# A change to a kernel

A Trainium2 kernel in raw Bass. Each change is traced through the code before it is run; then its result is given, and at the end why.

## The inputs

From the reference program:

~~~python
kernel_name = 'mk_gnn_resnorm_d2_gnn_r64_12c019'
_drawn_inputs = setup_inputs
def setup_inputs(seed: int=0):
    np.random.seed(seed)
    _w = jnp.asarray
    def _rec_inputs():
        import jax
        import jax.numpy as jnp
        _gk = jax.random.key(seed)
        x = 7.22e-05 + 1 * jax.random.normal(jax.random.fold_in(_gk, 1), (100000, 64), jnp.float32)
        src = jax.random.randint(jax.random.fold_in(_gk, 2), (50000,), 0, 100000, jnp.int32)
        dst = jnp.minimum((100000 * jax.random.uniform(jax.random.fold_in(_gk, 3), (50000,)) ** 2.0).astype(jnp.int32), 99999)
        _o = jnp.argsort(dst, stable=True)
        src = src[_o]
        dst = dst[_o]
        return (x, src, dst)
    x, src, dst = _rec_inputs()
    def _L0_gnn_setup():
        import jax, jax.numpy as jnp
        import numpy as np
        N = 2048
        IN_DIM = 64
        OUT_DIM = 64
        K = 6
        E = N * K
        key = jax.random.key(seed)
        k1, k2, k3, k4 = jax.random.split(key, 4)
        x = jax.random.normal(k1, (N, IN_DIM), dtype=jnp.float32)
        W = jax.random.normal(k2, (2 * IN_DIM, OUT_DIM), dtype=jnp.float32) / np.sqrt(2 * IN_DIM)
        b = jax.random.normal(k3, (OUT_DIM,), dtype=jnp.float32) * 0.01
        tgt = jnp.repeat(jnp.arange(N, dtype=jnp.int32), K)
        src = jax.random.randint(k4, (E,), 0, N, dtype=jnp.int32)
        edge_index = jnp.stack([tgt, src], axis=0)
        return {'x': x, 'W': W, 'b': b, 'edge_index': edge_index}
    _L0_gnn_all = _L0_gnn_setup()
    _L0_gnn_in = {k: v for k, v in _L0_gnn_all.items() if k in ('W', 'b')}
    del _L0_gnn_all
    def _L1_gnn_setup():
        import jax, jax.numpy as jnp
        import numpy as np
        N_NODES = 100000
        N_EDGES = 25000
        N_CHANNELS = 64
        HIDDEN_DIM = 32
        POLY_DEGREE = 5
        DEG_CLAMP = 1000000.0
        key = jax.random.key(seed)
        k1, k2, k3, k4, k5, k6 = jax.random.split(key, 6)
        x = jax.random.normal(k1, (N_NODES, N_CHANNELS), dtype=jnp.float32)
        edge_index = jax.random.randint(k2, (2, N_EDGES), 0, N_NODES, dtype=jnp.int32)
        fan1 = N_CHANNELS + 4
        W1 = jax.random.uniform(k3, (HIDDEN_DIM, fan1), jnp.float32, -1.0, 1.0) / np.sqrt(fan1)
        b1 = jax.random.uniform(k4, (HIDDEN_DIM,), jnp.float32, -1.0, 1.0) / np.sqrt(fan1)
        W2 = jax.random.uniform(k5, (POLY_DEGREE + 1, HIDDEN_DIM), jnp.float32, -1.0, 1.0) / np.sqrt(HIDDEN_DIM)
        b2 = jax.random.uniform(k6, (POLY_DEGREE + 1,), jnp.float32, -1.0, 1.0) / np.sqrt(HIDDEN_DIM)
        return {'x': x, 'edge_index': edge_index, 'W1': W1, 'b1': b1, 'W2': W2, 'b2': b2}
    _L1_gnn_all = _L1_gnn_setup()
    _L1_gnn_in = {k: v for k, v in _L1_gnn_all.items() if k in ('W1', 'b1', 'W2', 'b2')}
    del _L1_gnn_all
    return {'x': x, 'src': src, 'dst': dst, 'L0_gnn_W': _L0_gnn_in['W'], 'L0_gnn_b': _L0_gnn_in['b'], 'L1_gnn_W1': _L1_gnn_in['W1'], 'L1_gnn_b1': _L1_gnn_in['b1'], 'L1_gnn_W2': _L1_gnn_in['W2'], 'L1_gnn_b2': _L1_gnn_in['b2']}
def setup_inputs(seed=0):
    import zlib
    import numpy as np
    out = dict(_drawn_inputs(seed))
    spreads = {}
    factors = {'L0_gnn_b': 8.0}
    for name, (base, spread) in spreads.items():
        noise = np.random.default_rng([zlib.crc32(name.encode()), seed]).standard_normal(out[name].shape)
        drawn = base * np.exp(spread * noise) if base else spread * noise
        out[name] = jnp.asarray(drawn.astype(out[name].dtype))
    for name, factor in factors.items():
        out[name] = (out[name] * factor).astype(out[name].dtype)
    return out
~~~

## The kernel

This version passes the check below. Parts that the changes do not touch are left out, as marked.

~~~python
from contextlib import ExitStack, contextmanager
import concourse.bass as bass
from concourse import mybir
FP32, FP16, BF16 = mybir.dt.float32, mybir.dt.float16, mybir.dt.bfloat16
I32, U32, U8 = mybir.dt.int32, mybir.dt.uint32, mybir.dt.uint8
ALU = mybir.AluOpType
ACT = mybir.ActivationFunctionType
AX = mybir.AxisListType
ds = bass.ds
P = 128
N = 100000
C = 64
# ... lines 13 to 16 left out
NEG = -1e30
ROUND = 12582912.0
FAR = float(1 << 20)
# ... lines 20 to 23 left out
BANK = 512
ET = 392
EB = ET // 4
EARLY = 3
GT = 4
GPOS = GT * P
NG = 100
NT = NG * GT
NPOS = NG * GPOS
assert E + 2 * GPOS <= NPOS
BLK = 4
ZERO_ROW = NPOS
REC = 408 * P
REC_W = 17
FILLS = 50
FILL_W = N * C // P // FILLS
EXT = C + 2
KN = 10
# ... lines 42 to 47 left out
def semaphores(nc):
    held = []
    def sem(name):
        held.append(nc.alloc_semaphore(name))
        return held[-1]
    yield sem
    nc.clear_and_free_semaphores(held)
    nc.all_engine_barrier()
class Names:
    pass
class Chain:
    def __init__(self, eng, sem):
        self.eng, self.sem, self.n = eng, sem, 0
    def __call__(self, instruction):
        instruction.then_inc(self.sem, 1)
        self.n += 1
        self.eng.wait_ge(self.sem, self.n)
def settle(eng, k, *values):
    for v in values:
        eng.lower_val(v)
    eng.wait_ge(k.begun, 1)
    return values
def node_dma(eng, sem, dst, src):
    for a, b in zip(SPLIT, SPLIT[1:]):
        eng.dma_start(dst(a, b), src(a, b)).then_inc(sem, 16)
def build(nc, x, src, dst, W0, b0, W1, b1, W2, b2, out):
    def dram(name, shape, dt):
        return nc.dram_tensor(name, shape, dt).ap()
    d = Names()
    d.x, d.src, d.dst, d.out = x, src, dst, out
    d.W0, d.b0, d.W1, d.b1, d.W2, d.b2 = W0, b0, W1, b1, W2, b2
# ... lines 79 to 85 stand in the diff
    d.tab = [dram(f"tab{t}", [NPOS + P, C], FP32) for t in range(2)]
    with ExitStack() as keep:
        def sb(name, shape, dt=FP32):
            return keep.enter_context(nc.sbuf_tensor(name, shape, dt))
        k = Names()
        k.ident, k.upper, k.ones = sb("ident", [P, P]), sb("upper", [P, P]), sb("ones", [P, P])
# ... lines 92 to 107 stand in the diff
                mixing(nc, d, k, scope)
            with nc.sbuf_tensor("Xd", [P, NT, C], FP32) as Xd:
                k.Xd = Xd
                edge_pass(nc, d, k, "H5", gather=d.x1, store=d.tab[0], coef=5)
# ... lines 112 to 117 left out
def count_and_place(nc, d, k):
    with ExitStack() as scope:
        def sb(name, shape, dt=FP32):
            return scope.enter_context(nc.sbuf_tensor(name, shape, dt))
        sem = scope.enter_context(semaphores(nc))
# ... lines 123 to 125 left out
        pen = sb("pen", [P, BLK * P])
        mask = sb("mask", [P, GPOS])
        part = sb("part", [P, 2])
        fill = sb("fill", [P, FILL_W])
        edge_x = sb("edge_x", [P, EB, EARLY, C])
        x_at = sb("x_at", [P, ET + 8], U32)
# ... lines 132 to 137 stand in the diff
        const_ready, ids_ready, ids_blank = sem("const_ready"), sem("ids_ready"), sem("ids_blank")
# ... lines 139 to 144 stand in the diff
              nc.psum_tensor("tr_ps", [P, 4, BANK], FP32) as tr_ps, nc.Block() as block):
            @block.gpsimd
# ... lines 147 to 152 stand in the diff
                pool.memset(xpad[:, C + 1:C + 2], float(ZERO_ROW)).then_inc(init, 1)
                link(pool.memset(k.ident[:], 0.0))
                link(pool.affine_select(out=k.ident[:], in_=k.ident[:], compare_op=ALU.not_equal, fill=1.0,
                                        base=0, pattern=[[-1, P]], channel_multiplier=1))
# ... lines 157 to 159 left out
                link(pool.memset(mask[:], 1.0))
                link(pool.affine_select(out=mask[:], in_=mask[:], compare_op=ALU.is_gt, fill=0.0,
                                        base=GPOS - P, pattern=[[-1, GPOS]], channel_multiplier=1))
                pool.iota(part[:], [[-1, 2]], base=0, channel_multiplier=-2, allow_small_or_imprecise_dtypes=True)
# ... lines 164 to 169 stand in the diff
                dve.memset(ids[:], -1).then_inc(ids_blank, 1)
                link(dve.memset(rec0[:], 0.0))
                dve.memset(rec0[:, :, C:EXT], float(N)).then_inc(init, 1)
                dve.memset(x_at[:, ET:], 0)
                dve.wait_ge(ids_ready, 16 * 10)
                link(dve.tensor_copy(rows[:], ids[:]))
                link(dve.tensor_scalar(hirow[:], rows[:, 0], -(NR - 1) / 2, 1.0 / NR, ALU.add, ALU.mult))
                dve.tensor_scalar(hirow[:], hirow[:], ROUND, ROUND, ALU.add, ALU.subtract).then_inc(rows_ready, 1)
# ... lines 178 to 186 left out
                dve.tensor_scalar(pen[:], pen[:], 1.0, None, ALU.add).then_inc(keys_ready, 1)
            @block.tensor
            def _(pe):
                pe.wait_ge(const_ready, 1)
                pe.wait_ge(rows_ready, 1)
                for which in range(2):
                    for b in range(BLK):
                        last = pe.transpose(tr_ps[:, which, b * P:(b + 1) * P], rows[:, which, b, :], k.ident[:])
                    last.then_inc(tr_done, 1)
            @block.sync
            def _(sp):
                sp.wait_ge(ids_blank, 1)
                full = E // P
                for which, v in enumerate((d.src, d.dst)):
# ... lines 201 to 206 left out
                    sp.dma_start(ids[full - t:full - t + 1, which, BLK - 1, 0:E - full * P],
                                 v[full * P:E].unsqueeze(0)).then_inc(ids_ready, 16)
# ... lines 209 to 214 left out
                sp.wait_ge(rows_stored, 2 * BLK * 16)
        n_fills = 16 * (3 + FILLS)
        oh_ready, oh_used, far_done, dst_ready = (
            [sem(f"{nm}{s}") for s in range(2)] for nm in ("oh_ready", "oh_used", "far_done", "dst_ready"))
        zero_ready, counted, cch = sem("zero_ready"), sem("counted"), sem("cch")
        pref_in, pref_out = sem("pref_in"), sem("pref_out")
        at_ready, gathered, kept = ([sem(f"{nm}{s}") for s in range(2)] for nm in ("at_ready_x", "gathered_x", "kept_x"))
        with ExitStack() as inner:
            isb = lambda name, shape, dt=FP32: inner.enter_context(nc.sbuf_tensor(name, shape, dt))
# ... lines 224 to 229 left out
            at = isb("at_x", [P, 2, EARLY], U32)
# ... lines 231 to 237 left out
            block = inner.enter_context(nc.Block())
            @block.vector
            def _(dve):
# ... lines 241 to 287 left out
            def _(pool):
                with pool.Fori(0, EB // 2) as i:
                    for s in range(2):
                        again, before = settle(pool, k, i + 1, i)
                        pool.wait_ge(at_ready[s], again)
                        pool.wait_ge(kept[s], before)
                        for j in range(EARLY):
                            pool.indirect_dma_start(
                                out=rows_x[:, s, j, :], out_offset=None, in_=d.x,
                                in_offset=bass.IndirectOffsetOnAxis(ap=at[:, s, j:j + 1], axis=0),
                            ).then_inc(gathered[s], 16)
            @block.scalar
            def _(act):
                def fetch(i, s):
                    act.wait_ge(gathered[s], i * (16 * EARLY))
                    act.activation(at[:, s], x_at[:, ds(i * 8 + s * 4, EARLY)], ACT.Copy).then_inc(at_ready[s], 1)
                def dst_rows(i, u):
                    act.wait_ge(dst_ready[u], i)
                    for j in range(4):
                        last = act.activation(far[:, u, j], k.iota[:, 0:NROW], ACT.Abs, scale=-1.0,
                                              bias=hi[:, 1, ds(i * 2 + u + j * EB, 1)])
                    last.then_inc(far_done[u], 1)
                    act.wait_ge(far_done[u], i + 1)
                    act.wait_ge(oh_used[u], i)
                    act.activation(ohd[:, u], far[:, u], ACT.Relu, bias=1.0, scale=-1.0).then_inc(dst_ready[u], 1)
# ... lines 313 to 321 stand in the diff
                with act.Fori(0, EB // 2) as i:
                    for s in range(2):
                        dst_rows(i, s)
                        fetch(i + 1, s)
                        act.activation(edge_x[:, ds(i * 2 + s, 1)].rearrange("p a j c -> p (a j) c"), rows_x[:, s],
# ... lines 327 to 332 stand in the diff
                for w in range(3):
                    for h in range(2):
                        pe.matmul(cps[w][:, h, 0:NR], zero[:, 0:NP], zero[:, 0:NR], start=True, stop=True)
                with pe.Fori(0, EB // 2) as i:
# ... lines 337 to 350 left out
                pe.matmul(offps[:, 2:4], k.ones[0:NP, 0:NP], tot[:], start=True, stop=True).then_inc(pref_out, 1)
        two = lambda name: [sem(f"{name}{s}") for s in range(2)]
        rows_in, rows_used, dist_done, hiT_ready = two("rows_in"), two("rows_used"), two("dist_done"), two("hiT_ready")
        onehots, added, table_ready = two("onehots"), two("added"), two("table_ready")
        pos_ready = two("pos_ready")
        got, got_read = [sem(f"got{j}") for j in range(4)], [sem(f"got_read{j}") for j in range(4)]
        rec_ready, scattered, based = two("rec_ready"), two("scattered"), two("based")
        seeded, high_ready, low_left = sem("seeded"), two("high_ready"), two("low_left")
        late_at_ready, late_done = two("late_at_ready"), two("late_done")
        with ExitStack() as inner:
            isb = lambda name, shape, dt=FP32: inner.enter_context(nc.sbuf_tensor(name, shape, dt))
# ... lines 362 to 371 left out
            at, rank, base = isb("at", [P, 2, 4]), isb("rank", [P, 2, 4]), isb("base", [P, 2, 4])
            pos = isb("pos", [P, 2, 4], U32)
            rec = isb("rec_sb", [P, 2, 4, EXT])
            tps = [inner.enter_context(nc.psum_tensor(f"tps{s}", [NP, 2, BANK], FP32)) for s in range(2)]
            gps = [inner.enter_context(nc.psum_tensor(f"gps{j}", [P, BANK], FP32)) for j in range(4)]
            block = inner.enter_context(nc.Block())
            LAST = EB // 2 - 1
            @block.sync
            def _(sp):
                parts = d.node_max.rearrange("r f -> (r f)").rearrange("(p w) -> p w", p=P)
                sp.wait_ge(init, 4)
                for c in range(EB // 2, FILLS):
                    sp.dma_start(parts[:, c * FILL_W:(c + 1) * FILL_W], fill[:]).then_inc(fills, 16)
                with sp.Fori(0, EB // 2) as i:
                    sp.dma_start(parts[:, ds(i * FILL_W, FILL_W)], fill[:]).then_inc(fills, 16)
                    for s in range(2):
                        before, twice = settle(sp, k, i, i * 2)
                        sp.wait_ge(rows_used[s], before)
                        sp.wait_ge(dist_done[s], twice)
                        for to, of in ((hibc, d.hi_rows), (srcbc, d.src_rows)):
                            sp.dma_start(to[:, s], of[ds(i * GPOS + s * (ET // 2 * P), GPOS)].partition_broadcast(P)
                                         ).then_inc(rows_in[s], 16)
                sp.wait_ge(fills, n_fills)
            @block.vector
            def _(dve):
                def prepare(i, s):
                    dve.wait_ge(rows_in[s], i * 32 + 32)
                    for j in range(4):
                        t, n = ds(i * 4 + s * (ET // 2) + j, 1), (j + 1) * P
                        last = dve.scalar_tensor_tensor(eq[:, j, 0:n], srcbc[:, s, 0:n], recs[:, t, 1],
                                                        mask[:, GPOS - n:GPOS], ALU.is_equal, ALU.mult,
                                                        accum_out=rank[:, s, j:j + 1])
                    last.then_inc(rows_used[s], 1)
                    dve.wait_ge(added[s], i)
                    for j in range(4):
                        t = ds(i * 4 + s * (ET // 2) + j, 1)
                        dve.tensor_scalar(ohp[:, s, j], k.iota[:, 0:NROW], hi[:, 0, t], None, ALU.is_equal)
                        last = dve.tensor_scalar(ohc[:, s, j], k.iota[:], lo[:, 0, t], None, ALU.is_equal)
                    last.then_inc(onehots[s], 1)
                    dve.wait_ge(rows_used[s], i + 1)
                    dve.wait_ge(pos_ready[s], i)
                    dve.tensor_tensor(base[:, s], rank[:, s], pen[:, ds(i * 4 + s * (ET // 2), 4)], ALU.add
                                      ).then_inc(based[s], 1)
# ... lines 415 to 436 left out
            def _(pe):
# ... lines 438 to 470 left out
            def _(act):
                def rows(i, s):
                    act.wait_ge(rows_in[s], i * 32 + 32)
# ... lines 474 to 479 left out
                    act.activation(hiT[:, s], dist[:], ACT.Relu, bias=1.0, scale=-1.0).then_inc(hiT_ready[s], 1)
# ... lines 481 to 492 left out
                def high(s, batches):
                    act.wait_ge(added[s], batches)
                    act.activation(table[:, s, 0], tps[s][:, :, 0:NR], ACT.Copy).then_inc(high_ready[s], 1)
                def low(s, batches):
                    act.wait_ge(low_left[s], batches + 1)
                    act.activation(table[:, s, 1], tps[s][:, :, 0:NR], ACT.Copy).then_inc(table_ready[s], 1)
# ... lines 499 to 512 left out
                high(1, LAST)
                records(LAST, 0)
                rows(LAST, 1)
                low(1, LAST)
                high(0, LAST + 1)
# ... lines 518 to 524 stand in the diff
                        in_offset=bass.IndirectOffsetOnAxis(ap=late_at[:, s], axis=0),
                    ).then_inc(late_done[s], 16)
                for s in range(2):
                    pool.wait_ge(late_at_ready[s], 1)
                    gather(s)
                with pool.Fori(0, EB // 2) as i:
                    for s in range(2):
                        again, twice = settle(pool, k, i + 1, i + 2)
                        pool.wait_ge(pos_ready[s], again)
                        pool.wait_ge(rec_ready[s], again)
                        for j in range(4):
                            pool.indirect_dma_start(
                                out=d.rec, out_offset=bass.IndirectOffsetOnAxis(ap=pos[:, s, j:j + 1], axis=0),
                                in_=rec[:, s, j, :], in_offset=None, bounds_check=REC - 1, oob_is_err=False,
                            ).then_inc(scattered[s], 16)
                        settle(pool, k)
                        pool.wait_ge(late_at_ready[s], twice)
                        gather(s)
# ... lines 543 to 632 stand in the diff
    with ExitStack() as scope:
        def sb(nm, shape, dt=FP32):
            return scope.enter_context(nc.sbuf_tensor(f"{nm}_{name}", shape, dt))
        def ps(nm, shape):
            return [scope.enter_context(nc.psum_tensor(f"{nm}{s}_{name}", shape, FP32)) for s in range(2)]
        sem = scope.enter_context(semaphores(nc))
        def two(nm):
            return [sem(f"{nm}{s}_{name}") for s in range(2)]
        at = sb("at", [P, 2, GT], U32)
        to = sb("to", [P, 2, GT], U32) if scatter is not None else None
        rows = sb("rows", [P, 2, GT, width])
        own = sb("own", [P, 2, GT, C]) if not project and not first else None
# ... lines 645 to 659 stand in the diff
        away = two("away")
        begun, ich = (sem(f"{nm}_{name}") for nm in ("begun", "ich"))
        at_table = k.dst_at if first else k.last_at
        LAST = NG // 2 - 1
        block = scope.enter_context(nc.Block())
# ... lines 665 to 667 left out
        def _(pool):
            def gather_group(i, s):
                again, = settle(pool, k, i + 1)
                pool.wait_ge(at_ready[s], again)
                pool.wait_ge(z_ready[s], i)
                for j in range(GT):
# ... lines 674 to 676 left out
                    ).then_inc(gathered[s], 16)
            def scatter_group(i, s):
                again, = settle(pool, k, i + 1)
                pool.wait_ge(back_ready[s], again)
# ... lines 681 to 702 left out
            if scatter is not None:
                for s in range(2):
                    pool.wait_ge(away[s], NG // 2 * GT * 16)
        @block.sync
        def _(sp):
            if project:
                sp.wait_ge(zeros_set, 1)
                parts = d.node_sum.rearrange("r f -> (r f)").rearrange("(p w) -> p w", p=P)
                with sp.Fori(0, NG // 2) as i:
                    sp.dma_start(parts[:, ds(i * FILL_W, FILL_W)], zeros[:]).then_inc(fills, 16)
                    sp.dma_start(d.tab[1][ds(i * (2 * GPOS), 2 * GPOS), :].rearrange("(p r) f -> p (r f)", p=P),
                                 zeros[:, 0:2 * GPOS * C // P]).then_inc(fills, 16)
# ... lines 715 to 722 stand in the diff
                with sp.Fori(0, n) as i:
                    for s in range(2):
                        sp.wait_ge(back_ready[s], i + 1)
                        sp.dma_start(store[ds(i * (2 * GPOS) + s * GPOS, GPOS), :].rearrange("(j p) f -> p j f", p=P),
# ... lines 727 to 730 left out
        @block.scalar
        def _(act):
            def fetch(i, s):
                act.wait_ge(gathered[s], i * (GT * 16))
# ... lines 735 to 769 stand in the diff
            n = rounds(act)
            for s in range(2):
                fetch(0, s)
            with act.Fori(0, n) as i:
                prepare(i, 0)
# ... lines 775 to 777 left out
                fetch(i + 1, 1)
                give_back(i, 1)
        @block.vector
        def _(dve):
# ... lines 782 to 796 stand in the diff
                        dve.tensor_tensor(k.w[:, tiles], last_D, last_D, ALU.mult)
                        for j in range(GT):
                            D = rows[:, s, j, C:C + 1]
                            dve.tensor_scalar(k.Xd[:, ds(i * (2 * GT) + s * GT + j, 1), :].rearrange("p a c -> p (a c)"),
                                              rows[:, s, j, 0:C], D, None, ALU.mult)
# ... lines 802 to 804 left out
                    elif not project:
                        dve.wait_ge(own_ready[s], i + 1)
                        for j in range(GT):
                            last = dve.scalar_tensor_tensor(z[:, s, j], rows[:, s, j],
                                                            k.w[:, ds(i * (2 * GT) + s * GT + j, 1)],
                                                            own[:, s, j], ALU.mult, ALU.add)
                        last.then_inc(z_ready[s], 1)
                    dve.wait_ge((vT_done if project else zT_done)[s], i + 1)
# ... lines 813 to 830 stand in the diff
                else:
# ... lines 832 to 838 stand in the diff
                pe.wait_ge(scanned[s], i)
                pe.matmul(vT[s][:], k.Wb[:], xT[:, s], start=True, stop=True).then_inc(vT_done[s], 1)
            def turn_back(i, s):
                again, = settle(pe, k, i + 1)
                pe.wait_ge(scanned[s], again)
# ... lines 844 to 848 left out
            if project:
                pe.wait_ge(begun, 1)
                turn(0, 0)
                product(0, 0)
# ... lines 853 to 863 stand in the diff
                for s in range(2):
                    turn(i, s)
                    turn_back(i, s)
def node_pass(nc, d, k, scope, layer):
    def sb(nm, shape, dt=FP32):
        return scope.enter_context(nc.sbuf_tensor(f"{nm}_n{layer}", shape, dt))
    def ps(nm, shape):
        return scope.enter_context(nc.psum_tensor(f"{nm}_n{layer}", shape, FP32))
# ... lines 872 to 877 left out
        sb(nm, [NP, NBUF, KN]) for nm in ("total", "mean", "ssq", "std", "rstd", "rsq"))
# ... lines 879 to 881 left out
    if not layer:
        xT = sb("xT", [P, 2, KN // 2, P])
        xTp = ps("xTp", [P, KN // 2, P])
        ap = [ps(f"ap{s}", [NP, KN, C]) for s in range(2)]
        k.sums_ps = ps("sums", [1, BANK])
        zero = sb("zero", [P, BANK], BF16)
    with ExitStack() as sems:
        sem = sems.enter_context(semaphores(nc))
        (loaded, pre_done, y_done, sum_done, mean_done, cent_done, sq_done, ssq_done, std_done, rstd_done, rsq_done,
         res_done, side, stored, xT_done, xT_ready, a_done, summed) = (
            [sem(f"{nm}{s}_n{layer}") for s in range(NBUF)] for nm in (
                "loaded", "pre_done", "y_done", "sum_done", "mean_done", "cent_done", "sq_done", "ssq_done", "std_done",
                "rstd_done", "rsq_done", "res_done", "side", "stored", "xT_done", "xT_ready", "a_done", "summed"))
        zeroed = sem(f"zeroed_n{layer}")
        sum2_done = [sem(f"sum2_done{s}_n{layer}") for s in range(NBUF)]
        block = sems.enter_context(nc.Block())
# ... lines 898 to 914 left out
        def before(i, s, n, sems):
# ... lines 916 to 920 left out
        def wait_before(eng, i, s, n, sems):
            found = before(i, s, n, sems)
# ... lines 923 to 925 left out
        def _(sp):
            def load(i, s):
                cols = columns(i, s)
                sp.wait_ge(y_done[s], i)
                if not layer:
                    sp.wait_ge(xT_done[s], i)
                node_dma(sp, loaded[s], lambda a, b: xin[a:b, s], lambda a, b: table[a:b, cols, :])
                node_dma(sp, loaded[s], lambda a, b: agg[a:b, s], lambda a, b: edges[a:b, cols, :])
            def store(i, s):
                cols = columns(i, s)
                sp.wait_ge(res_done[s], i + 1)
                if not layer:
                    sp.wait_ge(side[s], i + 1)
                node_dma(sp, stored[s], lambda a, b: target[a:b, cols, :], lambda a, b: res[a:b, s])
            staggered(sp, (0, load), (4, store))
            for s in range(NBUF):
                sp.wait_ge(stored[s], NCH // NBUF * 32)
        @block.gpsimd
        def _(pool):
            def centre(i, s):
                pool.wait_ge(mean_done[s], i + 1)
                pool.wait_ge(res_done[s], i)
                pool.wait_ge(sq_done[s], i)
                pool.tensor_tensor(cent[:, s], y[:, s], bc(mean[:, s], C), ALU.subtract).then_inc(cent_done[s], 1)
            def scale(i, s):
                pool.wait_ge(cent_done[s], i + 1)
                pool.wait_ge(rstd_done[s], i + 1)
                pool.wait_ge(stored[s], i * 32)
                if not layer:
                    pool.wait_ge(summed[s], i)
                pool.tensor_tensor(res[:, s, :, 0:C], cent[:, s], bc(rstd[:, s], C), ALU.mult).then_inc(res_done[s], 1)
            staggered(pool, (2, scale), (0, centre))
        @block.scalar
        def _(act):
# ... lines 960 to 981 left out
        def _(dve):
# ... lines 983 to 1031 left out
        if not layer:
            @block.tensor
            def _(pe):
# ... lines 1035 to 1043 left out
                def product(i, s):
                    pe.wait_ge(xT_ready[s], i + 1)
                    wait_before(pe, i, s, 2, pre_done)
                    for j in range(KN // 2):
                        last = pe.matmul(ap[s % 2][:, 2 * j:2 * j + 2, :], xT[:, s % 2, j, 0:NP], k.Wd[:],
                                         start=True, stop=True)
                    last.then_inc(a_done[s], 1)
                def sums(i, s):
# ... lines 1052 to 1058 left out
def mixing(nc, d, k, scope):
    def sb(nm, shape):
        return scope.enter_context(nc.sbuf_tensor(nm, shape, FP32))
# ... lines 1062 to 1066 left out
    with ExitStack() as own:
        sem = own.enter_context(semaphores(nc))
        w_in, vch, to_pe, of_pe, to_act, of_act = (sem(x) for x in ("c_w_in", "c_vch", "c_to_pe", "c_of_pe", "c_to_act", "c_of_act"))
        cps = own.enter_context(nc.psum_tensor("c_ps", [P, BANK], FP32))
        block = own.enter_context(nc.Block())
        total = float(N * C)
        @block.sync
        def _(sp):
            sp.dma_start(w1[:], d.W1).then_inc(w_in, 16)
            sp.dma_start(b1[:], d.b1.unsqueeze(1)).then_inc(w_in, 16)
            sp.dma_start(b2[:], d.b2.unsqueeze(0)).then_inc(w_in, 16)
            with nc.allow_non_contiguous_dma(reason="192 weights, turned"):
                sp.dma_start(w2[:], d.W2.rearrange("k h -> h k")).then_inc(w_in, 16)
# ... lines 1080 to 1114 left out
        def _(act):
            act.wait_ge(to_act, 1)
            act.activation(feat[:, C + 1:C + 2], tiny[:, 3:4], ACT.Sqrt).then_inc(of_act, 1)
            act.wait_ge(to_act, 2)
            act.activation(cf[:, 0:NCOEF], lg[:, 0:NCOEF], ACT.Exp).then_inc(of_act, 1)
        @block.tensor
        def _(pe):
            pe.wait_ge(to_pe, 1)
            pe.matmul(cps[0:1, 0:1], qs[:], k.ones[0:NP, 0:1], start=True, stop=True).then_inc(of_pe, 1)
            pe.wait_ge(to_pe, 2)
            pe.matmul(cps[0:HID, 0:F], k.ones[0:1, 0:HID], feat[:], start=True, stop=True).then_inc(of_pe, 1)
            pe.wait_ge(to_pe, 3)
            pe.wait_ge(w_in, 64)
            pe.matmul(cps[0:1, 0:NCOEF], h[:, 1:2], w2[:], start=True, stop=True).then_inc(of_pe, 1)
            pe.wait_ge(to_pe, 4)
            pe.matmul(cps[:, 0:8], k.ones[0:1, 0:P], cf[:], start=True, stop=True).then_inc(of_pe, 1)
# ... lines 1131 to 1146 left out
~~~

## The check

Each version is built for the chip and then run in the instruction-level simulator with its race detector on. The run must end, and the outputs must be finite and agree with the reference within bounds. A version can fail by a data race, a semaphore race, a deadlock, NaN or inf, wrong values, a read of memory that it has not written, or a refusal by the build. The simulator fills memory that was never written with NaN and refuses most reads of bytes that still belong to an earlier tile. The race detector takes semaphore waits and drains, with what follows from them, as order. Queue order serves between TensorE's matmuls and transposes, except in the row-tile case below; on another engine it does not order a compute instruction's write after an earlier compute instruction's read, whatever the distance. It also counts as data races, when nothing orders them, two engines on one PSUM bank and 32-partition quadrant, reads included; two matmuls from different row tiles of one tiling mode into one bank and quadrant; and two Pool instructions in which different Q7 cores both read or both write the same 16 partitions, the cores being counted from each operand's start partition. A wait on an engine's compute instruction covers its earlier compute instructions. Most reads of SBUF or PSUM bytes last written under another tensor's name are refused, padding included.

## Change 1, to the kernel above

~~~diff
--- before.py
+++ after.py
@@ -79,7 +79,6 @@
     d.src_rows = dram("src_rows", [ET * P], FP32)
     d.hi_rows = dram("hi_rows", [ET * P], FP32)
     d.rec = dram("rec", [REC, EXT], FP32)
-    d.marks = dram("marks", [BLK * P * P], U8)
     d.node_max = dram("node_max", [N, C], FP32)
     d.node_sum = dram("node_sum", [N, C], FP32)
     d.x1 = dram("x1", [N + 1, EXT], FP32)
@@ -92,16 +91,14 @@
         k.iota = sb("iota", [P, NR], FP16)
         k.D, k.last, k.qsum = sb("D", [NP, NC]), sb("last", [NP, NC]), sb("qsum", [NP, NC])
         ahead = 2 * GT
-        k.dst_at = sb("dst_at", [P, BLK * P + ahead], U32)
-        k.to = sb("to", [P, BLK * P], U32)
+        k.dst_at, k.to = sb("dst_at", [P, NT + ahead], U32), sb("to", [P, NT], U32)
         k.last_at, k.w = sb("last_at", [P, NT + ahead], U32), sb("w", [P, NT])
         k.coef, k.eps, k.rounds = sb("coef", [P, 8]), sb("eps", [P, 1]), sb("rounds", [1, 1], I32)
-        k.Wd, k.Wb = sb("Wd", [P, P]), sb("Wb", [C + 1, C])
+        k.Wd, k.Wb = sb("Wd", [P, P]), sb("Wb", [EXT + 1, 2 * C])
         k.begun = nc.alloc_semaphore("begun")
         count_and_place(nc, d, k)
         with nc.sbuf_tensor("cont", [C, NPOS], U8) as cont:
             k.cont = cont
-            read_records(nc, d, k)
             edge_pass(nc, d, k, "M", stream=d.rec, scatter=d.node_max)
             with ExitStack() as scope:
                 node_pass(nc, d, k, scope, 0)
@@ -132,6 +129,7 @@
         rec0 = sb("rec0", [P, REC_W, EXT])
         zrow = sb("zrow", [P, C])
         xpad = sb("xpad", [1, EXT])
+        wa, wb = sb("wa", [P, C]), sb("wb", [P, C])
         start = sb("start", [NP, 2, NC])
         init = sem("init")
         fills, rec_filled = sem("fills"), sem("rec_filled")
@@ -139,6 +137,7 @@
         rows_ready, rows_stored = sem("rows_ready"), sem("rows_stored")
         tr_done, tr_free, keys_ready = sem("tr_done"), sem("tr_free"), sem("keys_ready")
         vch, pch = sem("vch"), sem("pch")
+        weights_in, blank_Wb = sem("weights_in"), sem("blank_Wb")
         with (nc.sbuf_tensor("ids", [P, 2, BLK, P], I32) as ids,
               nc.sbuf_tensor("id_rows", [P, 2, BLK, P], FP32) as rows,
               nc.sbuf_tensor("hirow", [P, BLK, P], FP32) as hirow,
@@ -147,6 +146,7 @@
             def _(pool):
                 pool.sem_inc(k.begun, 1)
                 link = Chain(pool, pch)
+                pool.memset(k.Wb[:], 0.0).then_inc(blank_Wb, 1)
                 pool.memset(fill[:], NEG).then_inc(init, 1)
                 pool.memset(zrow[:], 0.0).then_inc(init, 1)
                 link(pool.memset(xpad[:], 0.0))
@@ -164,6 +164,22 @@
                 pool.iota(k.iota[:], [[1, NR]], base=0, channel_multiplier=0, allow_small_or_imprecise_dtypes=True)
                 pool.memset(k.eps[:], EPS)
                 pool.memset(k.ones[:], 1.0).then_inc(const_ready, 1)
+                link(pool.memset(k.Wd[:], 0.0))
+                pool.wait_ge(weights_in, 6 * 16)
+                for h in range(2):
+                    a, b = h * C, (h + 1) * C
+                    link(pool.tensor_tensor(k.Wd[a:b, a:b], wa[a:b, :], wb[a:b, :], ALU.subtract))
+            @block.scalar
+            def _(act):
+                for h in range(2):
+                    act.dma_start(wa[h * C:(h + 1) * C, :], d.W0[0:C, :]).then_inc(weights_in, 16)
+                    act.dma_start(wb[h * C:(h + 1) * C, :], d.W0[C:2 * C, :]).then_inc(weights_in, 16)
+                act.wait_ge(blank_Wb, 1)
+                act.dma_start(k.Wb[0:C, 0:C], d.W0[C:2 * C, :]).then_inc(weights_in, 16)
+                act.dma_start(k.Wb[EXT:EXT + 1, 0:C], d.b0.unsqueeze(0)).then_inc(weights_in, 16)
+                act.wait_ge(const_ready, 1)
+                act.dma_start(k.Wb[EXT - 1:EXT, C:2 * C], k.ones[0:1, 0:C]).then_inc(weights_in, 16)
+                act.wait_ge(weights_in, 7 * 16)
             @block.vector
             def _(dve):
                 link = Chain(dve, vch)
@@ -313,9 +329,6 @@
                 for s in range(2):
                     fetch(0, s)
                 act.wait_ge(init, 4)
-                act.dma_start(d.rec.rearrange("(p a r) f -> p a (r f)", p=P, r=REC_W),
-                              rec0[:].rearrange("p r f -> p (r f)").unsqueeze(1).to_broadcast(
-                                  [P, REC // P // REC_W, REC_W * EXT])).then_inc(rec_filled, 16)
                 act.dma_start(d.x1[N:N + 1, :], xpad[:]).then_inc(fills, 16)
                 for tab in d.tab:
                     act.dma_start(tab[NPOS:NPOS + P, :], zrow[:]).then_inc(fills, 16)
@@ -327,6 +340,15 @@
                                        ACT.Copy).then_inc(kept[s], 1)
                 act.wait_ge(pref_in, 2)
                 act.activation(k.D[:], k.D[:], ACT.Sqrt).then_inc(pref_out, 1)
+            @block.sync
+            def _(sp):
+                parts = d.rec.rearrange("(p a r) f -> p a (r f)", p=P, r=REC_W)
+                sp.wait_ge(init, 4)
+                with sp.Fori(0, REC // P // REC_W) as c:
+                    done, = settle(sp, k, c)
+                    sp.wait_ge(kept[0], done)
+                    sp.dma_start(parts[:, ds(c, 1), :], rec0[:].rearrange("p r f -> p (r f)").unsqueeze(1)
+                                 ).then_inc(rec_filled, 16)
             @block.tensor
             def _(pe):
                 pe.wait_ge(zero_ready, 1)
@@ -518,7 +540,7 @@
                 records(LAST, 1)
             @block.gpsimd
             def _(pool):
-                pool.wait_ge(rec_filled, 16)
+                pool.wait_ge(rec_filled, REC // P // REC_W * 16)
                 def gather(s):
                     pool.indirect_dma_start(
                         out=late_x[:, s, :], out_offset=None, in_=d.x,
@@ -543,90 +565,6 @@
                 for s in range(2):
                     pool.wait_ge(scattered[s], EB // 2 * 64)
                     pool.wait_ge(late_done[s], (EB // 2 + 1) * 16)
-def read_records(nc, d, k):
-    with ExitStack() as scope:
-        def sb(name, shape, dt=FP32):
-            return scope.enter_context(nc.sbuf_tensor(name, shape, dt))
-        sem = scope.enter_context(semaphores(nc))
-        raw = sb("raw", [P, 2, P, EXT])
-        ids = sb("ids3", [P, BLK, P + 2, 2])
-        same = sb("same", [P, BLK, P], U8)
-        val = sb("val", [P, 2, BLK, P])
-        tmp = sb("tmp", [P, BLK, P])
-        ps = [scope.enter_context(nc.psum_tensor(f"idx_ps{w}", [P, BANK], FP32)) for w in range(2)]
-        loaded, taken, edges_in = [sem(f"loaded{s}") for s in range(2)], sem("taken"), sem("edges_in")
-        blank, marked, stored, bcast = sem("blank"), sem("marked"), sem("stored"), sem("bcast")
-        vch, tr_in, tr_out = sem("vch3"), sem("tr_in3"), sem("tr_out3")
-        wa, wb = sb("wa", [P, C]), sb("wb", [P, C])
-        weights_in, pch = sem("weights_in"), sem("pch3")
-        block = scope.enter_context(nc.Block())
-        @block.sync
-        def _(sp):
-            sp.wait_ge(blank, 1)
-            tiles = d.rec[1:1 + NPOS, :].rearrange("(t p) f -> t p f", p=P)
-            with nc.allow_non_contiguous_dma(reason="two ids for each tile"):
-                for b in range(BLK):
-                    n = min(P, NT - b * P)
-                    for end, at in ((0, b * P * P), (P + 1, b * P * P + P + 1)):
-                        v = d.rec[at:at + n * P, C:EXT].rearrange("(t p) f -> t p f", p=P)
-                        sp.dma_start(ids[0:n, b, end, :], v[:, 0, :]).then_inc(edges_in, 16)
-            for b in range(BLK):
-                n = min(P, NT - b * P)
-                if b >= 2:
-                    sp.wait_ge(taken, b - 1)
-                sp.dma_start(raw[0:n, b % 2], tiles[b * P:b * P + n]).then_inc(loaded[b % 2], 16)
-            sp.wait_ge(marked, 1)
-            sp.dma_start(d.marks.rearrange("(b t p) -> t b p", t=P, p=P), same[:]).then_inc(stored, 16)
-            sp.wait_ge(stored, 16)
-            q = NPOS // 4
-            for c in range(4):
-                sp.dma_start(k.cont[:, c * q:(c + 1) * q], d.marks[c * q:(c + 1) * q].partition_broadcast(C)
-                             ).then_inc(bcast, 16)
-            sp.wait_ge(bcast, 64)
-        @block.vector
-        def _(dve):
-            link = Chain(dve, vch)
-            dve.memset(ids[:], 0.0).then_inc(blank, 1)
-            dve.memset(k.dst_at[:, BLK * P:], 0)
-            dve.memset(k.last_at[:, NT:], 0)
-            dve.wait_ge(blank, 1)
-            for b in range(BLK):
-                n = min(P, NT - b * P)
-                dve.wait_ge(loaded[b % 2], 16 * (b // 2 + 1))
-                dve.tensor_copy(ids[0:n, b, 1:P + 1, :], raw[0:n, b % 2, :, C:EXT]).then_inc(taken, 1)
-            dve.wait_ge(taken, BLK)
-            dve.wait_ge(edges_in, 2 * BLK * 16)
-            src_of = lambda shift: ids[:, :, shift:shift + P, 1]
-            dve.tensor_tensor(same[:], src_of(1), src_of(0), ALU.is_equal).then_inc(marked, 1)
-            link(dve.tensor_copy(val[:, 0], ids[:, :, 1:P + 1, 0]))
-            link(dve.tensor_tensor(tmp[:], src_of(1), src_of(2), ALU.is_equal))
-            dve.scalar_tensor_tensor(val[:, 1], tmp[:], FAR, src_of(1), ALU.mult, ALU.add).then_inc(tr_in, 1)
-            dve.wait_ge(tr_out, 1)
-            dve.tensor_copy(k.dst_at[:, 0:BLK * P], ps[0][:])
-            link(dve.tensor_copy(k.to[:, 0:BLK * P], ps[1][:]))
-        @block.tensor
-        def _(pe):
-            pe.wait_ge(tr_in, 1)
-            for w in range(2):
-                for b in range(BLK):
-                    last = pe.transpose(ps[w][:, b * P:(b + 1) * P], val[:, w, b, :], k.ident[:])
-            last.then_inc(tr_out, 1)
-        @block.scalar
-        def _(act):
-            act.dma_start(k.Wb[0:C, :], d.W0[C:2 * C, :]).then_inc(weights_in, 16)
-            act.dma_start(k.Wb[C:C + 1, :], d.b0.unsqueeze(0)).then_inc(weights_in, 16)
-            for h in range(2):
-                act.dma_start(wa[h * C:(h + 1) * C, :], d.W0[0:C, :]).then_inc(weights_in, 16)
-                act.dma_start(wb[h * C:(h + 1) * C, :], d.W0[C:2 * C, :]).then_inc(weights_in, 16)
-            act.wait_ge(weights_in, 6 * 16)
-        @block.gpsimd
-        def _(pool):
-            link = Chain(pool, pch)
-            link(pool.memset(k.Wd[:], 0.0))
-            pool.wait_ge(weights_in, 6 * 16)
-            for h in range(2):
-                a, b = h * C, (h + 1) * C
-                link(pool.tensor_tensor(k.Wd[a:b, a:b], wa[a:b, :], wb[a:b, :], ALU.subtract))
 def edge_pass(nc, d, k, name, gather=None, stream=None, store=None, scatter=None, coef=None, inner=False):
     project, first = stream is not None, coef == 5
     width = EXT if first or project else C
@@ -645,15 +583,20 @@
         z = sb("z", [P, 2, GT, C]) if not project else rows
         sums = sb("sums", [C, 2, GPOS])
         back = sb("back", [P, 2, GT, C])
-        zT = ps("zT", [C, BANK])
+        zT = ps("zT", [EXT if project else C, BANK])
         backT = ps("backT", [P, BANK])
         if project:
             zeros = sb("zeros", [P, FILL_W])
             fills, zeros_set = sem("fills_M"), sem("zeros_set")
-            xT = sb("xT", [C + 1, 2, GPOS])
+            xT = sb("xT", [EXT + 1, 2, GPOS])
             pen = sb("pen", [C, 2, GPOS])
-            vT = ps("vT", [C, BANK])
+            behind = sb("behind", [P, 2, GT, 2])
+            goes_on = sb("goes_on", [P, 2, GT])
+            srcs = sb("srcs", [P, 2, GPOS + 1])
+            vT = ps("vT", [2 * C, BANK])
             xT_ready, pen_ready, vT_done = two("xT_ready"), two("pen_ready"), two("vT_done")
+            compared, ids_kept, marked = two("compared"), two("ids_kept"), two("marked")
+            srcs_ready = two("srcs_ready")
         at_ready, gathered = two("at_ready"), two("gathered")
         own_ready, z_ready, zT_done = two("own_ready"), two("z_ready"), two("zT_done")
         scanned, backT_done, back_ready = two("scanned"), two("backT_done"), two("back_ready")
@@ -715,8 +658,12 @@
                     for s in range(2):
                         before, = settle(sp, k, i)
                         sp.wait_ge(zT_done[s], before)
+                        sp.wait_ge(ids_kept[s], before)
                         sp.dma_start(rows[:, s], stream[ds(i * (2 * GPOS) + s * GPOS + 1, GPOS), :]
                                      .rearrange("(j p) f -> p j f", p=P)).then_inc(gathered[s], 16)
+                        with nc.allow_non_contiguous_dma(reason="two ids of each record"):
+                            sp.dma_start(behind[:, s], stream[ds(i * (2 * GPOS) + s * GPOS + 2, GPOS), C:EXT]
+                                         .rearrange("(j p) f -> p j f", p=P)).then_inc(gathered[s], 16)
                 sp.wait_ge(fills, NG // 2 * 32)
             if store is not None:
                 n = rounds(sp)
@@ -735,35 +682,40 @@
                 act.activation(at[:, s], at_table[:, ds(i * (2 * GT) + s * GT, GT)], ACT.Copy
                                ).then_inc(at_ready[s], 1)
             def prepare(i, s):
-                if project:
-                    act.wait_ge(scanned[s], i)
-                    act.activation(pen[:, s], k.cont[:, ds(i * (2 * GPOS) + s * GPOS, GPOS)], ACT.Copy,
-                                   bias=NEG, scale=-NEG).then_inc(pen_ready[s], 1)
-                elif not first:
+                if not first:
                     act.wait_ge(z_ready[s], i)
                     act.activation(own[:, s], k.Xd[:, ds(i * (2 * GT) + s * GT, GT), :], ACT.Copy,
                                    scale=k.coef[:, coef:coef + 1]).then_inc(own_ready[s], 1)
             def turned(i, s):
                 act.wait_ge(zT_done[s], i + 1)
                 act.wait_ge(vT_done[s], i)
-                act.activation(xT[0:C, s], zT[s][:], ACT.Copy).then_inc(xT_ready[s], 1)
+                act.activation(xT[0:EXT, s], zT[s][:], ACT.Copy).then_inc(xT_ready[s], 1)
+            def source(i, s):
+                act.wait_ge(vT_done[s], i + 1)
+                act.wait_ge(marked[s], i)
+                act.wait_ge(srcs_ready[1 - s], i + s)
+                act.activation(srcs[C:2 * C, s, 0:1], srcs[C:2 * C, 1 - s, GPOS:], ACT.Copy)
+                act.activation(srcs[C:2 * C, s, 1:], vT[s][C:2 * C, :], ACT.Copy).then_inc(srcs_ready[s], 1)
             def give_back(i, s):
                 act.wait_ge(backT_done[s], i + 1)
                 act.wait_ge(away[s], i * (16 if scatter is None else 16 * GT))
+                if project:
+                    act.wait_ge(ids_kept[s], i + 1)
                 if scatter is not None:
                     act.activation(to[:, s], k.to[:, ds(i * (2 * GT) + s * GT, GT)], ACT.Copy)
                 act.activation(back[:, s].rearrange("p j c -> p (j c)"), backT[s][:, 0:GT * C], ACT.Copy
                                ).then_inc(back_ready[s], 1)
             if project:
-                prepare(0, 0)
+                act.wait_ge(begun, 1)
                 turned(0, 0)
+                source(0, 0)
                 with act.Fori(0, LAST) as i:
                     for s in range(2):
-                        prepare(i + s, 1 - s)
                         turned(i + s, 1 - s)
+                        source(i + s, 1 - s)
                         give_back(i, s)
-                prepare(LAST, 1)
                 turned(LAST, 1)
+                source(LAST, 1)
                 for s in range(2):
                     give_back(LAST, s)
                 return
@@ -782,15 +734,27 @@
             n = rounds(dve)
             if project:
                 dve.memset(zeros[:], 0.0).then_inc(zeros_set, 1)
-                dve.memset(xT[C:C + 1, :, :], 1.0).then_inc(begun, 1)
+                dve.memset(srcs[C:2 * C, 1, GPOS:], -2.0)
+                dve.memset(xT[C:EXT + 1, :, :], 1.0).then_inc(begun, 1)
+                dve.memset(k.dst_at[:, NT:], 0)
+                dve.memset(k.last_at[:, NT:], 0)
             dve.memset(sums[:, 1, GPOS - 1:GPOS], 0.0).then_inc(ich, 1)
             dve.wait_ge(ich, 1)
             with dve.Fori(0, n) as i:
                 for s in range(2):
-                    if not project:
+                    tiles = ds(i * (2 * GT) + s * GT, GT)
+                    if project:
+                        dve.wait_ge(gathered[s], i * 32 + 32)
+                        dve.tensor_tensor(goes_on[:, s], rows[:, s, :, C + 1], behind[:, s, :, 1], ALU.is_equal
+                                          ).then_inc(compared[s], 1)
+                        dve.tensor_copy(k.dst_at[:, tiles], rows[:, s, :, C])
+                        dve.wait_ge(compared[s], i + 1)
+                        dve.scalar_tensor_tensor(k.to[:, tiles], goes_on[:, s], FAR, rows[:, s, :, C + 1],
+                                                 ALU.mult, ALU.add).then_inc(ids_kept[s], 1)
+                        dve.wait_ge(ids_kept[s], i + 1)
+                    else:
                         dve.wait_ge(gathered[s], i * (GT * 16) + GT * 16)
                         dve.wait_ge(zT_done[s], i)
-                        tiles = ds(i * (2 * GT) + s * GT, GT)
                     if first:
                         last_D = rows[:, s, :, C]
                         dve.tensor_copy(k.last_at[:, tiles], rows[:, s, :, C + 1])
@@ -813,18 +777,23 @@
                     dve.wait_ge(backT_done[s], i)
                     dve.wait_ge(scanned[1 - s], i + s)
                     state = sums[:, 1 - s, GPOS - 1:GPOS]
+                    cont = k.cont[:, ds(i * (2 * GPOS) + s * GPOS, GPOS)]
                     if project:
+                        dve.wait_ge(srcs_ready[s], i + 1)
+                        dve.tensor_tensor(cont, srcs[C:2 * C, s, 1:], srcs[C:2 * C, s, 0:GPOS], ALU.is_equal
+                                          ).then_inc(marked[s], 1)
+                        dve.wait_ge(marked[s], i + 1)
+                        dve.tensor_scalar(pen[:, s], cont, 1.0, -NEG, ALU.subtract, ALU.mult).then_inc(pen_ready[s], 1)
                         dve.wait_ge(pen_ready[s], i + 1)
-                        dve.tensor_tensor_scan(sums[:, s], pen[:, s], vT[s][:], state, ALU.add, ALU.max
+                        dve.tensor_tensor_scan(sums[:, s], pen[:, s], vT[s][0:C, :], state, ALU.add, ALU.max
                                                ).then_inc(scanned[s], 1)
                     else:
-                        cont = k.cont[:, ds(i * (2 * GPOS) + s * GPOS, GPOS)]
                         dve.tensor_tensor_scan(sums[:, s], cont, zT[s][:], state, ALU.mult, ALU.add
                                                ).then_inc(scanned[s], 1)
         @block.tensor
         def _(pe):
             def turn(i, s):
-                again, rows_in = settle(pe, k, i + 1, i * 16 + 16)
+                again, rows_in = settle(pe, k, i + 1, i * 32 + 32)
                 if project:
                     pe.wait_ge(gathered[s], rows_in)
                     pe.wait_ge(xT_ready[s], i)
@@ -832,7 +801,7 @@
                     pe.wait_ge(z_ready[s], again)
                     pe.wait_ge(scanned[s], i)
                 for j in range(GT):
-                    last = pe.transpose(zT[s][:, j * P:(j + 1) * P], z[:, s, j, 0:C], k.ident[:])
+                    last = pe.transpose(zT[s][:, j * P:(j + 1) * P], z[:, s, j, 0:EXT if project else C], k.ident[:])
                 last.then_inc(zT_done[s], 1)
             def product(i, s):
                 pe.wait_ge(xT_ready[s], i + 1)
@@ -853,11 +822,11 @@
                 with pe.Fori(0, LAST) as i:
                     for s in range(2):
                         turn(i + s, 1 - s)
+                        product(i + s, 1 - s)
                         turn_back(i, s)
-                        product(i + s, 1 - s)
                 turn(LAST, 1)
+                product(LAST, 1)
                 turn_back(LAST, 0)
-                product(LAST, 1)
                 turn_back(LAST, 1)
                 return
             with pe.Fori(0, rounds(pe)) as i:
~~~

### Trace

1. The diff, hunk by hunk.
- `d.marks` goes.
- `dst_at` becomes [128, 408], `to` [128, 400], `Wb` [67, 128]; the `read_records` call goes.
- `count_and_place` gains `wa`, `wb`, `weights_in`, `blank_Wb`, a memset of `Wb`, Pool work on `Wd` and seven scalar-queue DMAs.
- The one broadcast DMA into `d.rec` becomes 24 DMAs in a sync loop; the Pool wait on `rec_filled` becomes 24*16.
- `read_records` is deleted.
- `edge_pass` M: `zT` [66, 512], `vT` [128, 512], `xT` 67 rows, new `behind`, `goes_on`, `srcs`, semaphores `compared`, `ids_kept`, `marked`, `srcs_ready`; two DMAs per half-step; ids, `cont` and `pen` made on the vector engine; `source` on the scalar engine; `product` moved before `turn_back`.

2. The record fill. REC is 408*128 and REC_W is 17, so the loop makes 24 trips. Trip c waits `kept[0]` >= c; `kept[0]` reaches 49, so trip 23 is met. `rec0` is complete at `init` >= 4 (`fill`, `zrow`, `xpad`, `rec0`). The total is 24*16 = 384, which the Pool wait `REC // P // REC_W * 16` equals. No partial count is waited on, so this closes.

3. Layout of the widened product. `xT` rows 0 to 63 hold x, 64 and 65 the two ids, 66 the ones. `Wb` rows 0 to 63, columns 0 to 63, hold the weight; row 66 holds the bias there; row 65 holds ones in columns 64 to 127. Output rows 64 to 127 are therefore the id in column C + 1. Row 64 has zero weights from `pool.memset(k.Wb[:], 0.0)`, and the DMAs into `Wb` follow `act.wait_ge(blank_Wb, 1)`. One [128, 512] fp32 output is one bank; `zT`, `backT` and `vT` take six banks.

4. Ids and marks. Old `same` compared a record's id with the one before; `srcs` holds 512 ids with the previous one at index 0. Old `tmp` compared with the next record; `behind` is read at +2 against +1 for `rows`. The last access ends at 49*1024 + 512 + 2 + 512 = 51202, below 52224. `pen` is (cont - 1) * 1e30, so 0 or -1e30 as before. The first comparison is with -2.0, giving a break at position 0, where the state is 0 and must be dropped. Values close.

5. Orders on `srcs`. `source(0, 0)` reads `srcs[C:2*C, 1, GPOS:]`, set by the vector memset before the instruction that increments `begun`, which the scalar engine waits for. `source(i, 1)` reads slot 0's end; `source(i + 1, 0)` overwrites it after `srcs_ready[1]` >= i + 1, incremented after that read. The vector reader is covered by `marked[s]` >= i. Scalar reads `vT` at partitions 64 to 127, vector at 0 to 63, and the latter waits for `srcs_ready`. PE rewrites `vT` after `scanned[s]` >= i, and the vector engine had passed `srcs_ready[s]` >= i before that scan. This closes by transitivity.

6. Orders on rows. Each half-step adds 32 to `gathered[s]`; both readers wait i*32+32, the full count. The next DMAs wait for `zT_done[s]` and `ids_kept[s]`, the last readers of `rows` and `behind`. `give_back` waits `ids_kept[s]` >= i + 1 before reading `k.to`. `goes_on` is rewritten only after the vector engine's own wait on `ids_kept`.

7. Deadlock in the new order. PE runs turn(0,0), product(0,0), turn(0,1), product(0,1), turn_back(0,0), turn(1,0), product(1,0). product(0,1) needs `xT_ready[1]` >= 1 from turned(0,1), which follows source(0,0), which needs only `vT_done[0]` >= 1. turn_back(0,0) needs the scan that needs `srcs_ready[0]` >= 1. product(1,0) needs turned(1,0), after give_back(0,0), after turn_back(0,0). No cycle. At LAST, turn(49,1), product(49,1), then both turn_backs match turned, source and two give_backs.

8. The weights. On the scalar queue four DMAs fill `wa` and `wb`, two fill `Wb`, each `then_inc(weights_in, 16)`. Then `act.wait_ge(const_ready, 1)` and a seventh, `act.dma_start(k.Wb[EXT - 1:EXT, C:2 * C], k.ones[0:1, 0:C]).then_inc(weights_in, 16)`. The total is 112. Pool waits `pool.wait_ge(weights_in, 6 * 16)`, that is 96, and then reads `wa` and `wb`. Can 96 be reached without all four of those loads? The old block had exactly six DMAs, so 96 meant all.

9. Is the seventh held back until the first six land, or until Pool has passed? Before it the scalar engine waits only for `blank_Wb` and `const_ready`, never for `weights_in`. `const_ready` is incremented by Pool's memset of `k.ones`, before Pool's memset of `Wd` and before its wait at 96. So the seventh can be in flight with the first six while Pool waits. The value 96 may be sixteen increments from the seventh and 80 from the others, with part of a `wa` or `wb` load missing.

10. Does the queue order save it? All seven are on one queue, but the Trainium skill's DMA page says completion is not FIFO per issuing engine, that a semaphore counts separate engines, and that two DMAs in flight sharing one semaphore can satisfy a wait before the earlier has landed. A one-partition load such as the seventh posts most of its count at once on the hardware queue, which makes the substitution easier. `act.wait_ge(weights_in, 7 * 16)` is the scalar engine's own and comes after; it does not hold Pool. So the wait at 96 can be met by different sets of increments, and the reads of `wa` and `wb` lose their order as a consequence.

11. Remaining places. The Pool subtractions at partitions 0 and 64 are linked by `Chain`. `Wb` rows at 65 and 66 are written by DMA, which has no start-quadrant concern in the code. SBUF growth is about 4 KiB for `srcs` and small tensors, against the removed `raw` block. Lines that might hold another sync body in the counting block are left out.

12. Weighing. The edge pass traces clean. The ambiguous wait at 96 of 112 on `weights_in` lies in the first block, before anything else added can fail, and depends on no hidden line. The forecast is a semaphore race there, with the unordered reads of `wa` and `wb` as its companion.

Verdict before the run: it fails with a semaphore race (chance of passing: 13 in 100).

### Result

The version failed with a semaphore race.

~~~text
SemaphoreRace: Pool (I-80) waits for semaphore $114 weights_in >= 96, which can be met by Activation (I-86) (incremented it to 16), Activation (I-87) (incremented it to 32), Activation (I-88) (incremented it to 48), Activation (I-89) (incremented it to 64), Activation (I-91) (incremented it to 80), Activation (I-92) (incremented it to 96) and also by Activation (I-87) (incremented it to 32), Activation (I-88) (incremented it to 48), Activation (I-89) (incremented it to 64), Activation (I-91) (incremented it to 80), Activation (I-92) (incremented it to 96), Activation (I-94) (incremented it to 112): on hardware the wait may pass after either.
~~~

## Trying a fix

Steps 8 to 10 already name this fault. Pool (I-80) is the wait for 96 on `weights_in`; the message's second set omits I-86, the first `wa` load, and counts I-94, the load of ones into `Wb`, which reaches 112. The wait must demand all seven increments.

~~~diff
--- before.py
+++ after.py
@@ -166,5 +166,5 @@
                 pool.memset(k.ones[:], 1.0).then_inc(const_ready, 1)
                 link(pool.memset(k.Wd[:], 0.0))
-                pool.wait_ge(weights_in, 6 * 16)
+                pool.wait_ge(weights_in, 7 * 16)
                 for h in range(2):
                     a, b = h * C, (h + 1) * C
~~~

At 112 every one of the seven loads is counted, so no other set meets the wait and both `wa` and `wb` have landed. The seventh load needs only `blank_Wb` and `const_ready`, both raised before Pool's wait, so no cycle arises. No space or semaphore is added. The risk left is a later fault that this early stop hid, in the new record fill, the widened product or an unprinted line; the printed orders and counts there close. Chance of passing: 80 in 100.

The patched version passed the check.

The pass confirms that 112 clears the semaphore race and that the later passes meet the check; the patched version was not run on a chip. The patch cures the fault. Pool now also waits for the load of ones into `k.Wb`, which it does not read. "The wait must demand all seven increments" is too strong: a semaphore of its own for the seventh load would also make 96 exact.

## Why change 1 failed

The check's rule, printed in the message, is that one wait may not be met by different sets of increments. Before the change the six loads were all that `weights_in` counted, so 96 was the full total.

A chip can be harmed. The Trainium skill's DMA page states that completion is not FIFO per issuing engine, and that DMAs in flight sharing a semaphore can fill a count before an earlier one has landed. Pool could subtract stale weights into `k.Wd`; this was not run on a chip.

The trace in hindsight. The forecast of a semaphore race was right. Steps 8 to 10 decided it: the total against the wait, the seventh DMA not held back, and no completion order on the queue.

Step 10 is unsupported where it says that the seventh load "posts most of its count at once": the DMA page sets the engine count from the slowest dimension that is not of size 1, which for this row is 64 elements, and 16 divides 64. The verdict does not need that sentence.

Step 11 is wrong to set the growth against the removed `raw` block: `raw` lived only inside `read_records`, whose scope closed before `edge_pass` began, so its removal frees nothing there. The step also rested on an estimate of space and on left-out lines; the patched version, which differs only in the wait, settles that the space fits. Its pass also settles, for the check, the doubts closed in steps 2 to 7. The failing run reported no companion race on `wa` and `wb`, and the patched version has none, since 112 covers those loads.

To carry over. When a DMA is added to a semaphore that other DMAs already count on, recompute every wait on it: a wait below the new total can be ambiguous unless the increments that it does not count are ordered after the increments that the wait counts, or after the wait itself.
